# A change to a kernel

A Trainium2 kernel in raw Bass. Each change is traced through the code before it is run; then its result is given, and at the end why.

## The inputs

From the reference program:

~~~python
kernel_name = 'mk_cond_resid_d4_seqx_r8_8c8696'
~~~

The reference program's inputs, by name, type and shape:

~~~text
x: float32 [8, 256, 128]
cond_8: float32 [8, 8]
L0_cond_weight: float32 [8, 128, 128]
L0_cond_mask: float32 [128, 128]
L0_cond_bias: float32 [128]
L1_cond_W_base: float32 [128, 128]
L1_cond_b_base: float32 [128]
L1_cond_As: float32 [8, 16, 128]
L1_cond_Bs: float32 [8, 128, 16]
L2_cond_skill_gate: float32 [8, 128, 512]
L2_cond_skill_up: float32 [8, 128, 512]
L2_cond_skill_down: float32 [8, 512, 128]
L2_cond_shared_gate: float32 [128, 512]
L2_cond_shared_up: float32 [128, 512]
L2_cond_shared_down: float32 [512, 128]
L3_cond_W_up: float32 [8, 256, 128]
L3_cond_b_up: float32 [8, 256]
L3_cond_W_gate: float32 [8, 256, 128]
L3_cond_b_gate: float32 [8, 256]
L3_cond_W_down: float32 [8, 128, 256]
L3_cond_b_down: float32 [8, 128]
~~~

## The kernel

This version passes the check below.

~~~python
from contextlib import ExitStack
import numpy as np
import concourse.bass as bass
from concourse import mybir
F32 = mybir.dt.float32
F32R = mybir.dt.float32r
I32 = mybir.dt.int32
ALU = mybir.AluOpType
ACT = mybir.ActivationFunctionType
AX_X = mybir.AxisListType.X
P = 128
B, S, D = 8, 256, 128
E = 8
RANK = 16
LORA_SCALE = 32.0 / RANK
I_MOE = 512
H_L3 = 256
TOKENS = B * S
PAIR = 2 * S
PAIRS = B // 2
SLAB = 3 * 256
SLAB_GU = 512
HALVES = I_MOE // 256
SLABS_EXPERTS = E * HALVES
SLABS_L3 = E
SHARED_AT = (SLABS_EXPERTS + SLABS_L3) * SLAB
SLABS = SLABS_EXPERTS + SLABS_L3 + HALVES
MOE_LAYER_SCALE = 1.0 / 12
TBLK = D // RANK
UNITS_SHARED = PAIRS * 4
UNITS_ROUTED = B * 4
PREPS = UNITS_ROUTED + B
R0 = UNITS_SHARED
T0 = UNITS_SHARED + UNITS_ROUTED
W_SLOTS = 4
H_SLOTS = 4
DOWN_LAG = 3
ACC_AT = 2
ACC_BIAS = 2
WARM_UP = 6
GU_DVE = 256
GU_DVE_L3 = 128
DVE_ROUNDS = 3
POOL_SUMS = range(2, 4)
OUT_GROUPS = ((0, 1), (1, 2), (4, 5), (2, 3), (3, 4), (5, 6), (6, 7), (7, 8))
DMA = 16
C_BLOCK = 0
C_DELTA = C_BLOCK + E
C_RANK = C_DELTA + RANK
C_IDENT = C_RANK + E
C_COLS = C_IDENT + P
def build(nc, xT, cond, consts, w_l0, lin, vecs, slabs, outT):
    with ExitStack() as ctx:
        def sb(name, shape, dt=F32):
            return ctx.enter_context(nc.sbuf_tensor(name, shape, dt))
        def bank(name):
            return ctx.enter_context(nc.psum_tensor(name, [P, 512], F32))
        def sem(name):
            return ctx.enter_context(nc.semaphore(name))
        w_all = sb("w_all", [P, SLABS * SLAB])
        x_in = sb("x_in", [P, TOKENS])
        cond_sb = sb("cond_sb", [P, B, E])
        const_sb = sb("const_sb", [P, C_COLS])
        w_l0_sb = sb("w_l0_sb", [P, TBLK, P])
        lin_sb = sb("lin_sb", [P, 4, P])
        vec_sb = sb("vec_sb", [P, 2 + 5 * E])
        block_of = const_sb[:, C_BLOCK:C_BLOCK + E]
        delta = const_sb[:, C_DELTA:C_DELTA + RANK]
        rank_e = const_sb[:, C_RANK:C_RANK + E]
        ident = const_sb[:, C_IDENT:C_IDENT + P]
        mask, lora_a, lora_bT, w_baseT = (lin_sb[:, k, :] for k in range(4))
        bias_l0, bias_l1 = vec_sb[:, 0:1], vec_sb[:, 1:2]
        bias_l3 = vec_sb[:, 2:].rearrange("p (k e) -> p k e", e=E)
        cond_blk = sb("cond_blk", [P, B, E])
        cond_row = sb("cond_row", [P, B])
        cond_scaled = sb("cond_scaled", [P, B])
        y_diag = sb("y_diag", [P, B, RANK])
        lora_bw = sb("lora_bw", [P, B, P])
        base_i = sb("base_i", [P, P])
        w0_b = sb("w0_b", [P, B, P])
        r1_b = sb("r1_b", [P, B, P])
        m_b = sb("m_b", [P, B, P])
        c_b = sb("c_b", [P, B])
        x_res = sb("x_res", [P, TOKENS])
        x_hi = sb("x_hi", [P, TOKENS], F32R)
        x_lo = sb("x_lo", [P, TOKENS], F32R)
        top1 = sb("top1", [P, B])
        shifted = sb("shifted", [P, B, E])
        expd = sb("expd", [P, B, E])
        exp_sum = sb("exp_sum", [P, B])
        probs = sb("probs", [P, B, E])
        hit = sb("hit", [P, 2, B, E])
        key = sb("key", [P, B, E])
        first = sb("first", [P, 2, B])
        one_hot = sb("one_hot", [P, 2, B, E])
        rest = sb("rest", [P, B, E])
        top2 = sb("top2", [P, B])
        picked = sb("picked", [P, 2, B, E])
        w_pick = sb("w_pick", [P, 2, B])
        w_sum = sb("w_sum", [P, B])
        w_norm = sb("w_norm", [P, 2, B])
        w_part = sb("w_part", [P, 2, B])
        w_route = sb("w_route", [P, 2 * B])
        slab_at = sb("slab_at", [1, PREPS], I32)
        bias_prod = sb("bias_prod", [P, 5, B, E])
        bias_b = sb("bias_b", [P, 5, B])
        sh_hi = sb("sh_hi", [P, HALVES * SLAB], F32R)
        sh_lo = sb("sh_lo", [P, HALVES * SLAB], F32R)
        w_hi = sb("w_hi", [P, W_SLOTS, SLAB], F32R)
        w_lo = sb("w_lo", [P, W_SLOTS, SLAB], F32R)
        h_act = sb("h_act", [P, 2, 512])
        h_full = sb("h_full", [P, H_SLOTS, 512])
        h_hi = sb("h_hi", [P, H_SLOTS, 512], F32R)
        h_lo = sb("h_lo", [P, H_SLOTS, 512], F32R)
        zeros = sb("zeros", [P, S])
        silu_first = sb("silu_first", [P, 1])
        gate_ps = [bank("gate0"), bank("gate1")]
        up_ps = [bank("up0"), bank("up1")]
        acc_ps = ctx.enter_context(nc.psum_tensor("acc", [P, 2 * 512], F32))
        spare = [bank("spare0"), bank("spare1")]
        last_gate = [gate_ps[1][:, 0:S], gate_ps[0][:, 0:S]]
        last_up = [up_ps[1][:, 0:S], spare[1][:, 0:S]]
        m_banks = [gate_ps[0], up_ps[0], gate_ps[1], up_ps[1]]
        c_banks = [acc_ps[:, 0:512], acc_ps[:, 512:1024]]
        d_small, d_vecs, d_lin, d_w_l0, d_x, d_shared, d_experts, d_l3 = (
            sem(n) for n in ("d_small", "d_vecs", "d_lin", "d_w_l0", "d_x", "d_shared", "d_experts", "d_l3"))
        d_out = sem("d_out")
        dve_step, zeros_ready = sem("dve_step"), sem("zeros_ready")
        scaled_ready, bias_prod_ready = sem("scaled_ready"), sem("bias_prod_ready")
        y_ready, bw_ready = sem("y_ready"), sem("bw_ready")
        w0_sum, lora_sum = sem("w0_sum"), sem("lora_sum")
        w0_ready, r1_ready = sem("w0_ready"), sem("r1_ready")
        m_sum, m_ready = sem("m_sum"), sem("m_ready")
        c_sum = sem("c_sum")
        x2_sum, x2_ready, x2_hi, x2_lo = sem("x2_sum"), sem("x2_ready"), sem("x2_hi"), sem("x2_lo")
        shift_ready, exp_ready, table_ready = sem("shift_ready"), sem("exp_ready"), sem("table_ready")
        sh_hi_ready, sh_lo_ready = sem("sh_hi_ready"), sem("sh_lo_ready")
        gate_ready, up_ready = sem("gate_ready"), sem("up_ready")
        act_done, prod_done = sem("act_done"), sem("prod_done")
        h_hi_done, h_lo_done = sem("h_hi_done"), sem("h_lo_done")
        down_done = sem("down_done")
        acc_read = sem("acc_read")
        gu_hi_done, gu_lo_done, gu_lo2_done = sem("gu_hi_done"), sem("gu_lo_done"), sem("gu_lo2_done")
        wd_hi_done, wd_lo_done = sem("wd_hi_done"), sem("wd_lo_done")
        biased, summed = sem("biased"), sem("summed")
        x3_hi, x3_lo = sem("x3_hi"), sem("x3_lo")
        block = ctx.enter_context(nc.Block())
        def acc(group, n):
            return acc_ps[:, bass.ds((group % 2) * 512, n)]
        def l3_acc(t):
            return (acc(0, S), acc(1, S), spare[0][:, 0:S])[t % 3]
        def slab_of(engine, q):
            return engine.value_load(slab_at[0:1, bass.ds(q, 1)], min_val=0, max_val=SHARED_AT - SLAB)
        def rows(ap, b):
            return ap.unsqueeze(1).to_broadcast([P, b, ap.shape[-1]])
        @block.sync
        def _(sp):
            sp.dma_start(cond_sb[:, :, :], cond.unsqueeze(0).to_broadcast([P, B, E])).then_inc(d_small, DMA)
            sp.dma_start(const_sb[:, :], consts).then_inc(d_small, DMA)
            sp.dma_start(lin_sb[:, :, :], lin).then_inc(d_lin, DMA)
            sp.dma_start(x_in[:, :], xT).then_inc(d_x, DMA)
            sp.dma_start(w_all[:, SHARED_AT:], slabs[:, SHARED_AT:]).then_inc(d_shared, DMA)
            for e in range(E):
                at = slice(e * HALVES * SLAB, (e + 1) * HALVES * SLAB)
                sp.dma_start(w_all[:, at], slabs[:, at]).then_inc(d_experts, DMA)
            for e in range(0, E, 2):
                at = slice((SLABS_EXPERTS + e) * SLAB, (SLABS_EXPERTS + e + 2) * SLAB)
                sp.dma_start(w_all[:, at], slabs[:, at]).then_inc(d_l3, DMA)
            for first_b, after_b in OUT_GROUPS:
                last_b = after_b - 1
                if last_b in POOL_SUMS:
                    sp.wait_ge(summed, last_b - POOL_SUMS[0] + 1)
                else:
                    sp.wait_ge(acc_read, ACC_BIAS + PAIRS + B + last_b + 1)
                at = slice(first_b * S, after_b * S)
                sp.dma_start(outT[:, at], x_in[:, at]).then_inc(d_out, DMA)
            sp.wait_ge(d_out, len(OUT_GROUPS) * DMA)
        @block.tensor
        def _(pe):
            def mm(out, lhsT, rhs, start, stop):
                return nc.tensor.matmul(out, lhsT, rhs, start=start, stop=stop)
            def split_product(out, a_hi, a_lo, b_hi, b_lo, start=True, stop=True):
                mm(out, a_hi, b_hi, start, False)
                mm(out, a_hi, b_lo, False, False)
                return mm(out, a_lo, b_hi, False, stop)
            pe.wait_ge(zeros_ready, 1)
            for _ in range(WARM_UP):
                mm(acc_ps[:, 0:S], zeros[:, 0:P], zeros[:], True, True)
            pe.wait_ge(y_ready, 1)
            pe.wait_ge(d_w_l0, DMA)
            for k in range(2):
                for i in range(4):
                    last = mm(spare[k][:, i * P:(i + 1) * P], w_l0_sb[:, 4 * k + i, :],
                              y_diag[:].rearrange("p b t -> p (b t)"), True, True)
                last.then_inc(w0_sum, 1)
                pe.wait_ge(bw_ready, k + 1)
                mm(gate_ps[k][:], lora_a, lora_bw[:, 4 * k:4 * k + 4, :].rearrange("p b o -> p (b o)"),
                   True, True).then_inc(lora_sum, 1)
            pe.wait_ge(d_vecs, DMA)
            def bias_and_matrix(k):
                pe.wait_ge(r1_ready, k + 1)
                for b in range(4 * k, 4 * k + 4):
                    last = mm(c_banks[k][:, b % 4:b % 4 + 1], r1_b[:, b, :], bias_l0, True, True)
                last.then_inc(c_sum, 1)
                pe.wait_ge(w0_ready, 2)
                for b in range(4 * k, 4 * k + 4):
                    at = (b % 2) * P
                    last = mm(m_banks[b // 2][:, at:at + P], w0_b[:, b, :], r1_b[:, b, :], True, True)
                    if b % 2 == 1:
                        last.then_inc(m_sum, 1)
            bias_and_matrix(0)
            pe.wait_ge(d_x, DMA)
            def x2(p):
                pe.wait_ge(m_ready, p + 1)
                if p >= 2:
                    pe.wait_ge(x2_ready, p - 1)
                for k in range(2):
                    b = 2 * p + k
                    last = mm(spare[p % 2][:, k * S:(k + 1) * S], m_b[:, b, :],
                              x_in[:, b * S:(b + 1) * S], True, True)
                last.then_inc(x2_sum, 1)
            def banks_free(u, first_use):
                if not first_use:
                    pe.wait_ge(act_done, u - 1 if not isinstance(u, int) or u <= T0 + 1 else T0 + 2 * (u - 1 - T0))
                    pe.wait_ge(prod_done, u - 1)
            def shared_up(p, c, first_use=False):
                u = 4 * p + c
                banks_free(u, first_use)
                at = (c // 2) * SLAB + (c % 2) * P
                tok = bass.ds(p * PAIR, PAIR)
                for out, off, done in ((gate_ps[c % 2], 0, gate_ready), (up_ps[c % 2], 256, up_ready)):
                    w = slice(at + off, at + off + P)
                    split_product(out[:], sh_hi[:, w], sh_lo[:, w], x_hi[:, tok], x_lo[:, tok]).then_inc(done, 1)
            def hidden_split(u):
                pe.wait_ge(h_hi_done, u + 1)
                pe.wait_ge(h_lo_done, u + 1)
            def acc_bank_free(group):
                pe.wait_ge(acc_read, group + 1)
            def shared_down(p, c):
                u = 4 * p + c
                hidden_split(u)
                if c == 0:
                    acc_bank_free(p)
                at = (c // 2) * SLAB + SLAB_GU + (c % 2) * P
                w = slice(at, at + P)
                split_product(acc(p, 512), sh_hi[:, w], sh_lo[:, w], h_hi[:, c, :], h_lo[:, c, :],
                              c == 0, c == 3).then_inc(down_done, 1)
            def slab_up(u, q, slot, b):
                banks_free(u, False)
                pe.wait_ge(gu_hi_done, q + 1)
                pe.wait_ge(gu_lo_done, q + 1)
                pe.wait_ge(gu_lo2_done, q + 1)
                tok = bass.ds(b * S, S)
                for out, off, done in ((gate_ps[slot % 2], 0, gate_ready), (up_ps[slot % 2], 256, up_ready)):
                    for c in range(2):
                        w = slice(off + c * P, off + (c + 1) * P)
                        last = split_product(out[:, c * S:(c + 1) * S], w_hi[:, slot, w], w_lo[:, slot, w],
                                             x_hi[:, tok], x_lo[:, tok])
                    last.then_inc(done, 1)
            def slab_down(u, q, slot, out, start, stop):
                hidden_split(u)
                pe.wait_ge(wd_hi_done, q + 1)
                pe.wait_ge(wd_lo_done, q + 1)
                for c in range(2):
                    w = slice(SLAB_GU + c * P, SLAB_GU + (c + 1) * P)
                    h = slice(c * S, (c + 1) * S)
                    last = split_product(out, w_hi[:, slot, w], w_lo[:, slot, w],
                                         h_hi[:, slot, h], h_lo[:, slot, h],
                                         start and c == 0, stop and c == 1)
                last.then_inc(down_done, 1)
            def routed_down(b, j):
                if j == 0:
                    acc_bank_free(PAIRS + b)
                slab_down(R0 + 4 * b + j, 4 * b + j, j, acc(b, S), j == 0, j == 3)
            x2(0)
            bias_and_matrix(1)
            pe.wait_ge(x2_hi, 1)
            pe.wait_ge(x2_lo, 1)
            for c in range(4):
                pe.wait_ge(sh_hi_ready, c // 2 + 1)
                pe.wait_ge(sh_lo_ready, c // 2 + 1)
                if c < 2:
                    pe.wait_ge(m_ready, 2 * (c + 1))
                shared_up(0, c, first_use=c < 2)
                if c + 1 < PAIRS:
                    x2(c + 1)
                if c >= DOWN_LAG:
                    shared_down(0, c - DOWN_LAG)
            with pe.Fori(1, PAIRS) as p:
                pe.wait_ge(x2_hi, p + 1)
                pe.wait_ge(x2_lo, p + 1)
                for c in range(4):
                    shared_up(p, c)
                    shared_down(p if c >= DOWN_LAG else p - 1, (c - DOWN_LAG) % 4)
            for j in range(4):
                slab_up(R0 + j, j, j, 0)
                if j < DOWN_LAG:
                    shared_down(PAIRS - 1, 4 + j - DOWN_LAG)
                else:
                    routed_down(0, j - DOWN_LAG)
            with pe.Fori(1, B) as b:
                for j in range(4):
                    slab_up(R0 + 4 * b + j, 4 * b + j, j, b)
                    routed_down(b if j >= DOWN_LAG else b - 1, (j - DOWN_LAG) % 4)
            def l3_down(t):
                if t < 2:
                    acc_bank_free(PAIRS + B + t)
                elif t >= 3:
                    pe.wait_ge(acc_read, ACC_BIAS + PAIRS + B + t - 2)
                slab_down(T0 + t, UNITS_ROUTED + t, t % 4, l3_acc(t), True, True)
            def last_gate_up():
                t = B - 1
                q = UNITS_ROUTED + t
                banks_free(T0 + t, False)
                pe.wait_ge(gu_hi_done, q + 1)
                pe.wait_ge(gu_lo_done, q + 1)
                pe.wait_ge(gu_lo2_done, q + 1)
                tok = slice(t * S, (t + 1) * S)
                for c in range(2):
                    if c == 1:
                        pe.wait_ge(act_done, T0 + 2 * t)
                    for out, off, done in ((last_gate[c], 0, gate_ready), (last_up[c], 256, up_ready)):
                        w = slice(off + c * P, off + (c + 1) * P)
                        split_product(out, w_hi[:, t % 4, w], w_lo[:, t % 4, w],
                                      x_hi[:, tok], x_lo[:, tok]).then_inc(done, 1)
            def last_down():
                t = B - 1
                pe.wait_ge(acc_read, ACC_BIAS + PAIRS + B + t - 2)
                pe.wait_ge(wd_hi_done, PREPS)
                pe.wait_ge(wd_lo_done, PREPS)
                for c in range(2):
                    pe.wait_ge(h_hi_done, T0 + t + 1 + c)
                    pe.wait_ge(h_lo_done, T0 + t + 1 + c)
                    w = slice(SLAB_GU + c * P, SLAB_GU + (c + 1) * P)
                    h = slice(c * S, (c + 1) * S)
                    last = split_product(l3_acc(t), w_hi[:, t % 4, w], w_lo[:, t % 4, w],
                                         h_hi[:, t % 4, h], h_lo[:, t % 4, h], c == 0, c == 1)
                last.then_inc(down_done, 1)
            for t in range(B):
                pe.wait_ge(x3_hi, t + 1)
                pe.wait_ge(x3_lo, t + 1)
                if t == B - 1:
                    last_gate_up()
                else:
                    slab_up(T0 + t, UNITS_ROUTED + t, t % 4, t)
                if t < DOWN_LAG:
                    routed_down(B - 1, 4 + t - DOWN_LAG)
                else:
                    l3_down(t - DOWN_LAG)
            for t in range(B - DOWN_LAG, B - 1):
                l3_down(t)
            last_down()
        @block.scalar
        def _(act):
            act.dma_start(w_l0_sb[:, :, :], w_l0).then_inc(d_w_l0, DMA)
            act.dma_start(vec_sb[:, :], vecs).then_inc(d_vecs, DMA)
            act.wait_ge(shift_ready, 1)
            nc.scalar.activation(expd[:], shifted[:], ACT.Exp).then_inc(exp_ready, 1)
            act.wait_ge(d_shared, DMA)
            for k in range(HALVES):
                at = slice(k * SLAB, (k + 1) * SLAB)
                nc.scalar.activation(sh_hi[:, at], w_all[:, SHARED_AT + k * SLAB:SHARED_AT + (k + 1) * SLAB],
                                     ACT.Copy).then_inc(sh_hi_ready, 1)
            def x2(p):
                act.wait_ge(x2_sum, p + 1)
                act.wait_ge(acc_read, p // 2 + 1)
                for b in (2 * p, 2 * p + 1):
                    last = nc.scalar.activation(x_res[:, b * S:(b + 1) * S],
                                                spare[p % 2][:, (b % 2) * S:(b % 2 + 1) * S],
                                                ACT.Identity, bias=c_b[:, b:b + 1])
                last.then_inc(x2_ready, 1)
                act.wait_ge(x2_ready, p + 1)
                at = slice(p * PAIR, (p + 1) * PAIR)
                nc.scalar.activation(x_hi[:, at], x_res[:, at], ACT.Copy).then_inc(x2_hi, 1)
            x2(0)
            def gelu(u, k):
                act.wait_ge(gate_ready, u + 1)
                if not (isinstance(u, int) and u < 2):
                    act.wait_ge(prod_done, u - 1)
                nc.scalar.activation(h_act[:, k, :], gate_ps[k][:], ACT.Gelu_apprx_tanh).then_inc(act_done, 1)
            def round_h(u, slot):
                act.wait_ge(prod_done, u + 1)
                if not (isinstance(u, int) and u < H_SLOTS):
                    act.wait_ge(down_done, u + 1 - H_SLOTS)
                nc.scalar.activation(h_hi[:, slot, :], h_full[:, slot, :], ACT.Copy).then_inc(h_hi_done, 1)
            def round_gate_up(q):
                slot = q % 4 if isinstance(q, int) else q[1]
                q = q if isinstance(q, int) else q[0]
                at = act.value_load(slab_at[0:1, bass.ds(q, 1)], min_val=0, max_val=SHARED_AT - SLAB)
                if not (isinstance(q, int) and q < 4):
                    act.wait_ge(up_ready, q + R0 - 3)
                nc.scalar.activation(w_hi[:, slot, 0:SLAB_GU], w_all[:, bass.ds(at, SLAB_GU)],
                                     ACT.Copy).then_inc(gu_hi_done, 1)
            def round_down(q):
                slot = q % 4 if isinstance(q, int) else q[1]
                q = q if isinstance(q, int) else q[0]
                at = act.value_load(slab_at[0:1, bass.ds(q, 1)], min_val=0, max_val=SHARED_AT - SLAB)
                if not (isinstance(q, int) and q < 4):
                    act.wait_ge(down_done, q + R0 - 3)
                nc.scalar.activation(w_hi[:, slot, SLAB_GU:], w_all[:, bass.ds(at + SLAB_GU, SLAB - SLAB_GU)],
                                     ACT.Copy).then_inc(wd_hi_done, 1)
            gelu(0, 0)
            for c in range(1, 4):
                x2(c)
                gelu(c, c % 2)
                round_h(c - 1, c - 1)
            with act.Fori(1, PAIRS - 1) as p:
                for c in range(4):
                    gelu(4 * p + c, c % 2)
                    round_h(4 * p + c - 1, (c - 1) % 4)
            act.wait_ge(table_ready, 1)
            act.wait_ge(d_experts, E * DMA)
            for c in range(4):
                u = 4 * (PAIRS - 1) + c
                gelu(u, u % 2)
                round_h(u - 1, (u - 1) % 4)
                if c >= 1:
                    round_gate_up(c - 1)
                if c == 3:
                    round_down(0)
            def routed_batch(b, static):
                for j in range(4):
                    u = R0 + 4 * b + j
                    gelu(u, j % 2)
                    round_h(u - 1, (j - 1) % 4)
                    round_gate_up(4 * b + j + 3 if static else (4 * b + j + 3, (j + 3) % 4))
                    round_down(4 * b + j + 1 if static else (4 * b + j + 1, (j + 1) % 4))
            routed_batch(0, True)
            act.wait_ge(d_l3, E // 2 * DMA)
            with act.Fori(1, B) as b:
                routed_batch(b, False)
            def add_bias(t):
                act.wait_ge(down_done, T0 + t + 1)
                act.wait_ge(acc_read, ACC_BIAS + PAIRS + B + t)
                nc.scalar.activation(x_in[:, t * S:(t + 1) * S], l3_acc(t), ACT.Identity,
                                     bias=bias_b[:, 4, t:t + 1]).then_inc(acc_read, 1)
            nc.scalar.activation(silu_first[:], cond_sb[:, 0, 0:1], ACT.Silu)
            for t in range(B - 1):
                u = T0 + t
                act.wait_ge(gate_ready, u + 1)
                act.wait_ge(prod_done, u - 1)
                for c in range(2):
                    nc.scalar.activation(h_act[:, t % 2, c * S:(c + 1) * S],
                                         gate_ps[t % 2][:, c * S:(c + 1) * S], ACT.Silu,
                                         bias=bias_b[:, c, t:t + 1]).then_inc(act_done, 1)
                round_h(u - 1, (u - 1) % 4)
                if UNITS_ROUTED + t + 3 < PREPS:
                    round_gate_up(UNITS_ROUTED + t + 3)
                if t == DVE_ROUNDS:
                    act.wait_ge(wd_hi_done, UNITS_ROUTED + 1 + DVE_ROUNDS)
                if DVE_ROUNDS <= t < B - 2:
                    round_down(UNITS_ROUTED + t + 1)
            t = B - 1
            u = T0 + t
            act.wait_ge(prod_done, u - 1)
            for c in range(2):
                act.wait_ge(gate_ready, u + 1 + c)
                nc.scalar.activation(h_act[:, t % 2, c * S:(c + 1) * S], last_gate[c], ACT.Silu,
                                     bias=bias_b[:, c, t:t + 1]).then_inc(act_done, 1)
                if c == 0:
                    add_bias(2)
                    round_h(u - 1, (u - 1) % 4)
                    round_down(PREPS - 1)
            add_bias(3)
            act.wait_ge(down_done, u + 1 - H_SLOTS)
            for c in range(2):
                act.wait_ge(prod_done, u + 1 + c)
                h = slice(c * S, (c + 1) * S)
                nc.scalar.activation(h_hi[:, t % 4, h], h_full[:, t % 4, h], ACT.Copy).then_inc(h_hi_done, 1)
        @block.gpsimd
        def _(pool):
            pool.wait_ge(scaled_ready, 1)
            pool.wait_ge(d_lin, DMA)
            for k in range(2):
                bb = slice(4 * k, 4 * k + 4)
                nc.gpsimd.tensor_tensor(lora_bw[:, bb], rows(lora_bT, 4),
                                        cond_scaled[:, bb].unsqueeze(2).to_broadcast([P, 4, P]),
                                        ALU.mult).then_inc(bw_ready, 1)
            pool.wait_ge(d_shared, DMA)
            for k in range(HALVES):
                at = slice(k * SLAB, (k + 1) * SLAB)
                pool.wait_ge(sh_hi_ready, k + 1)
                nc.gpsimd.tensor_tensor(sh_lo[:, at], w_all[:, SHARED_AT + k * SLAB:SHARED_AT + (k + 1) * SLAB],
                                        sh_hi[:, at].bitcast(F32), ALU.subtract).then_inc(sh_lo_ready, 1)
            for p in range(1, PAIRS):
                pool.wait_ge(x2_hi, p + 1)
                at = slice(p * PAIR, (p + 1) * PAIR)
                nc.gpsimd.tensor_tensor(x_lo[:, at], x_res[:, at], x_hi[:, at].bitcast(F32),
                                        ALU.subtract).then_inc(x2_lo, 1)
            pool.wait_ge(table_ready, 1)
            pool.wait_ge(d_vecs, DMA)
            for k in range(5):
                nc.gpsimd.tensor_tensor(bias_prod[:, k], rows(bias_l3[:, k], B), one_hot[:, 0],
                                        ALU.mult).then_inc(bias_prod_ready, 1)
            def lo_down(q, slot):
                at = pool.value_load(slab_at[0:1, bass.ds(q, 1)], min_val=0, max_val=SHARED_AT - SLAB)
                pool.wait_ge(wd_hi_done, q + 1)
                nc.gpsimd.tensor_tensor(w_lo[:, slot, SLAB_GU:], w_all[:, bass.ds(at + SLAB_GU, SLAB - SLAB_GU)],
                                        w_hi[:, slot, SLAB_GU:].bitcast(F32), ALU.subtract).then_inc(wd_lo_done, 1)
            def lo_gate_up(q, slot, split=GU_DVE):
                at = pool.value_load(slab_at[0:1, bass.ds(q, 1)], min_val=0, max_val=SHARED_AT - SLAB)
                pool.wait_ge(gu_hi_done, q + 1)
                n = SLAB_GU - split
                nc.gpsimd.tensor_tensor(w_lo[:, slot, split:SLAB_GU], w_all[:, bass.ds(at + split, n)],
                                        w_hi[:, slot, split:SLAB_GU].bitcast(F32),
                                        ALU.subtract).then_inc(gu_lo2_done, 1)
            def lo_x3(b):
                pool.wait_ge(x3_hi, b + 1)
                at = bass.ds(b * S, S)
                nc.gpsimd.tensor_tensor(x_lo[:, at], x_res[:, at], x_hi[:, at].bitcast(F32),
                                        ALU.subtract).then_inc(x3_lo, 1)
            pool.wait_ge(table_ready, 1)
            pool.wait_ge(d_experts, E * DMA)
            for q in range(3):
                lo_gate_up(q, q)
            lo_down(0, 0)
            for q in range(4):
                lo_gate_up(q + 3, (q + 3) % 4)
                lo_down(q + 1, (q + 1) % 4)
            pool.wait_ge(d_l3, E // 2 * DMA)
            with pool.Fori(1, B) as b:
                for j in range(4):
                    lo_gate_up(4 * b + j + 3, (j + 3) % 4)
                    lo_down(4 * b + j + 1, (j + 1) % 4)
                    if j == 3:
                        lo_x3(b - 1)
            for q in range(UNITS_ROUTED + 1, PREPS):
                if q + 2 < PREPS:
                    lo_gate_up(q + 2, (q + 2) % 4, GU_DVE_L3)
                lo_down(q, q % 4)
                if q == UNITS_ROUTED + 4:
                    lo_x3(B - 1)
            for t in POOL_SUMS:
                pool.wait_ge(acc_read, ACC_BIAS + PAIRS + B + t + 1)
                at = slice(t * S, (t + 1) * S)
                nc.gpsimd.tensor_tensor(x_in[:, at], x_in[:, at], x_res[:, at], ALU.add).then_inc(summed, 1)
        @block.vector
        def _(dve):
            V = nc.vector
            steps = [0]
            def then(ins):
                steps[0] += 1
                ins.then_inc(dve_step, 1)
                dve.wait_ge(dve_step, steps[0])
            def over_e(ap):
                return ap.unsqueeze(2).to_broadcast([P, B, E])
            def choose():
                then(V.tensor_tensor(hit[:, 0], cond_sb[:], over_e(top1[:]), ALU.is_equal))
                then(V.tensor_tensor(key[:], hit[:, 0], rows(rank_e, B), ALU.mult))
                then(V.tensor_reduce(first[:, 0], key[:], AX_X, ALU.max))
                then(V.tensor_tensor(one_hot[:, 0], rows(rank_e, B), over_e(first[:, 0]), ALU.is_equal))
            def choose_second():
                then(V.scalar_tensor_tensor(rest[:], one_hot[:, 0], -3.0e38, cond_sb[:], ALU.mult, ALU.add))
                then(V.tensor_reduce(top2[:], rest[:], AX_X, ALU.max))
                then(V.tensor_tensor(hit[:, 1], rest[:], over_e(top2[:]), ALU.is_equal))
                then(V.tensor_tensor(key[:], hit[:, 1], rows(rank_e, B), ALU.mult))
                then(V.tensor_reduce(first[:, 1], key[:], AX_X, ALU.max))
                then(V.tensor_tensor(one_hot[:, 1], rows(rank_e, B), over_e(first[:, 1]), ALU.is_equal))
            def weigh():
                dve.wait_ge(exp_ready, 1)
                then(V.tensor_reduce(exp_sum[:], expd[:], AX_X, ALU.add))
                then(V.reciprocal(exp_sum[:], exp_sum[:]))
                then(V.tensor_tensor(probs[:], expd[:], over_e(exp_sum[:]), ALU.mult))
                then(V.tensor_tensor(picked[:].rearrange("p k b e -> p k (b e)"),
                                     one_hot[:].rearrange("p k b e -> p k (b e)"),
                                     rows(probs[:].rearrange("p b e -> p (b e)"), 2), ALU.mult))
                then(V.tensor_reduce(w_pick[:], picked[:], AX_X, ALU.add))
            def normalise():
                then(V.tensor_tensor(w_sum[:], w_pick[:, 0], w_pick[:, 1], ALU.add))
                then(V.reciprocal(w_sum[:], w_sum[:]))
                then(V.tensor_tensor(w_norm[:], w_pick[:], rows(w_sum[:], 2), ALU.mult))
                then(V.tensor_scalar(w_part[:], w_norm[:], 1.0 - MOE_LAYER_SCALE, None, ALU.mult))
                then(V.scalar_tensor_tensor(w_route[:].rearrange("p (b k) -> p k b", k=2), w_norm[:],
                                            MOE_LAYER_SCALE, w_part[:], ALU.mult, ALU.add))
            def tabulate():
                table = slab_at[0:1, 0:UNITS_ROUTED].rearrange("p (b k h) -> p k b h", k=2, h=HALVES)
                for k in range(2):
                    for h in range(HALVES):
                        V.tensor_scalar(table[:, k, :, h], first[0:1, k], -float(HALVES * SLAB),
                                        float((E * HALVES + h) * SLAB), ALU.mult, ALU.add)
                V.tensor_scalar(slab_at[0:1, UNITS_ROUTED:], first[0:1, 0], -float(SLAB),
                                float((SLABS_EXPERTS + E) * SLAB), ALU.mult, ALU.add).then_inc(table_ready, 1)
            def choose_biases():
                then(V.tensor_reduce(bias_b[:], bias_prod[:], AX_X, ALU.add))
            V.memset(zeros[:], 0.0).then_inc(zeros_ready, 1)
            dve.wait_ge(d_small, 2 * DMA)
            then(V.tensor_tensor(cond_blk[:], cond_sb[:], rows(block_of, B), ALU.mult))
            then(V.tensor_reduce(cond_row[:], cond_blk[:], AX_X, ALU.add))
            V.tensor_tensor(y_diag[:], cond_row[:].unsqueeze(2).to_broadcast([P, B, RANK]),
                            rows(delta, B), ALU.mult).then_inc(y_ready, 1)
            V.tensor_scalar(cond_scaled[:], cond_row[:], LORA_SCALE, None, ALU.mult).then_inc(scaled_ready, 1)
            then(V.tensor_reduce(top1[:], cond_sb[:], AX_X, ALU.max))
            V.tensor_tensor(shifted[:], cond_sb[:], over_e(top1[:]), ALU.subtract).then_inc(shift_ready, 1)
            choose()
            dve.wait_ge(d_lin, DMA)
            then(V.tensor_tensor(base_i[:], ident, w_baseT, ALU.add))
            for k in range(2):
                dve.wait_ge(w0_sum, k + 1)
                kk = slice(4 * k, 4 * k + 4)
                V.tensor_tensor(
                    w0_b[:].rearrange("o b (k t) -> o k b t", t=RANK)[:, kk],
                    spare[k][:].rearrange("o (k b t) -> o k b t", k=4, t=RANK),
                    mask.rearrange("o (k t) -> o k t", t=RANK)[:, kk].unsqueeze(2).to_broadcast([P, 4, B, RANK]),
                    ALU.mult).then_inc(w0_ready, 1)
                dve.wait_ge(lora_sum, k + 1)
                V.tensor_tensor(r1_b[:, 4 * k:4 * k + 4, :], gate_ps[k][:].rearrange("c (b o) -> c b o", b=4),
                                rows(base_i[:], 4), ALU.add).then_inc(r1_ready, 1)
            dve.wait_ge(r1_ready, 2)
            dve.wait_ge(d_vecs, DMA)
            for k in range(PAIRS):
                if k % 2 == 0:
                    dve.wait_ge(c_sum, k // 2 + 1)
                    V.tensor_scalar(c_b[:, 2 * k:2 * k + 4], c_banks[k // 2][:, 0:4], bias_l1, None,
                                    ALU.add).then_inc(acc_read, 1)
                dve.wait_ge(m_sum, k + 1)
                bb = slice(2 * k, 2 * k + 2)
                V.tensor_tensor(m_b[:, bb, :],
                                m_banks[k][:, 0:2 * P].rearrange("c (b o) -> c b o", b=2),
                                r1_b[:, bb, :], ALU.add).then_inc(m_ready, 1)
                if k == 1:
                    choose_second()
                if k == 2:
                    dve.wait_ge(x2_hi, 1)
                    V.tensor_tensor(x_lo[:, 0:PAIR], x_res[:, 0:PAIR], x_hi[:, 0:PAIR].bitcast(F32),
                                    ALU.subtract).then_inc(x2_lo, 1)
            tabulate()
            def lo_h(u, slot):
                dve.wait_ge(h_hi_done, u + 1)
                V.tensor_tensor(h_lo[:, slot, :], h_full[:, slot, :], h_hi[:, slot, :].bitcast(F32),
                                ALU.subtract).then_inc(h_lo_done, 1)
            def full_slot_free(u):
                if not (isinstance(u, int) and u < H_SLOTS):
                    dve.wait_ge(h_lo_done, u + 1 - H_SLOTS)
            def product(u, slot, weight=None):
                k = slot % 2
                full_slot_free(u)
                dve.wait_ge(act_done, u + 1)
                dve.wait_ge(up_ready, u + 1)
                if weight is None:
                    ins = V.tensor_tensor(h_full[:, slot, :], h_act[:, k, :], up_ps[k][:], ALU.mult)
                else:
                    ins = V.scalar_tensor_tensor(h_full[:, slot, :], h_act[:, k, :], weight, up_ps[k][:],
                                                 ALU.mult, ALU.mult)
                ins.then_inc(prod_done, 1)
            def add_acc(group, n, down):
                at = group * n
                dve.wait_ge(down_done, down)
                V.tensor_tensor(x_res[:, bass.ds(at, n)], acc(group, n), x_res[:, bass.ds(at, n)],
                                ALU.add).then_inc(acc_read, 1)
            def round_x3(b):
                dve.wait_ge(acc_read, ACC_BIAS + PAIRS + b + 1)
                at = bass.ds(b * S, S)
                V.tensor_copy(x_hi[:, at], x_res[:, at]).then_inc(x3_hi, 1)
            def lo_gate_up(q, slot, at=None, split=GU_DVE):
                if at is None:
                    at = slab_of(dve, q)
                dve.wait_ge(gu_hi_done, q + 1)
                V.tensor_tensor(w_lo[:, slot, 0:split], w_all[:, bass.ds(at, split)],
                                w_hi[:, slot, 0:split].bitcast(F32), ALU.subtract).then_inc(gu_lo_done, 1)
            product(0, 0)
            for c in range(1, 4):
                product(c, c)
                lo_h(c - 1, c - 1)
                if c == 1:
                    weigh()
                if c == 2:
                    normalise()
                if c == 3:
                    dve.wait_ge(bias_prod_ready, 5)
                    choose_biases()
            def shared_pair(p, last):
                for c in range(4):
                    u = 4 * p + c
                    product(u, c)
                    lo_h(u - 1, (c - 1) % 4)
                    if c == ACC_AT:
                        add_acc(p - 1, PAIR, 4 * p)
                    if last and c >= 1:
                        lo_gate_up(c - 1, c - 1)
            with dve.Fori(1, PAIRS - 1) as p:
                shared_pair(p, False)
            dve.wait_ge(table_ready, 1)
            dve.wait_ge(d_experts, E * DMA)
            shared_pair(PAIRS - 1, True)
            def routed_batch(b, start):
                for j in range(4):
                    u = R0 + 4 * b + j
                    product(u, j, w_route[:, bass.ds(2 * b + j // 2, 1)])
                    lo_h(u - 1, (j - 1) % 4)
                    if j == ACC_AT:
                        if start:
                            add_acc(PAIRS - 1, PAIR, R0)
                        else:
                            add_acc(b - 1, S, R0 + 4 * b)
                    if j == 3 and not start:
                        round_x3(b - 1)
                    lo_gate_up(4 * b + j + 3, (j + 3) % 4)
            routed_batch(0, True)
            dve.wait_ge(d_l3, E // 2 * DMA)
            with dve.Fori(1, B) as b:
                routed_batch(b, False)
            def round_down(q, at):
                dve.wait_ge(wd_hi_done, q)
                dve.wait_ge(down_done, q + R0 - 3)
                V.tensor_copy(w_hi[:, q % 4, SLAB_GU:],
                              w_all[:, bass.ds(at + SLAB_GU, SLAB - SLAB_GU)]).then_inc(wd_hi_done, 1)
            l3_at = {}
            def l3_slab(q):
                if q not in l3_at:
                    l3_at[q] = slab_of(dve, q)
                return l3_at[q]
            def finish(t):
                dve.wait_ge(down_done, T0 + t + 1)
                at = slice(t * S, (t + 1) * S)
                V.scalar_tensor_tensor(x_in[:, at], l3_acc(t), bias_b[:, 4, t:t + 1], x_res[:, at],
                                       ALU.add, ALU.add).then_inc(acc_read, 1)
            for t in range(B - 1):
                u = T0 + t
                dve.wait_ge(up_ready, u + 1)
                full_slot_free(u)
                for c in range(2):
                    dve.wait_ge(act_done, T0 + 2 * t + c + 1)
                    at = slice(c * S, (c + 1) * S)
                    last = V.scalar_tensor_tensor(h_full[:, t % 4, at], up_ps[t % 2][:, at],
                                                  bias_b[:, 2 + c, t:t + 1], h_act[:, t % 2, at],
                                                  ALU.add, ALU.mult)
                last.then_inc(prod_done, 1)
                if t < DVE_ROUNDS:
                    l3_slab(UNITS_ROUTED + t + 1)
                if UNITS_ROUTED + t + 3 < PREPS:
                    l3_slab(UNITS_ROUTED + t + 3)
                lo_h(u - 1, (u - 1) % 4)
                if t < DVE_ROUNDS:
                    round_down(UNITS_ROUTED + t + 1, l3_slab(UNITS_ROUTED + t + 1))
                if t == ACC_AT:
                    add_acc(B - 1, S, T0)
                if t == ACC_AT + 1:
                    round_x3(B - 1)
                if 4 <= t < 4 + POOL_SUMS[0]:
                    finish(t - 4)
                if UNITS_ROUTED + t + 3 < PREPS:
                    q = UNITS_ROUTED + t + 3
                    lo_gate_up(q, q % W_SLOTS, l3_slab(q), GU_DVE_L3)
            t = B - 1
            u = T0 + t
            full_slot_free(u)
            for c in range(2):
                dve.wait_ge(act_done, T0 + 2 * t + c + 1)
                dve.wait_ge(up_ready, u + 1 + c)
                at = slice(c * S, (c + 1) * S)
                V.scalar_tensor_tensor(h_full[:, t % 4, at], last_up[c], bias_b[:, 2 + c, t:t + 1],
                                       h_act[:, t % 2, at], ALU.add, ALU.mult).then_inc(prod_done, 1)
                if c == 0:
                    lo_h(u - 1, (u - 1) % 4)
            dve.wait_ge(acc_read, ACC_BIAS + PAIRS + B + 4)
            finish(4)
            for c in range(2):
                dve.wait_ge(h_hi_done, u + 1 + c)
                h = slice(c * S, (c + 1) * S)
                V.tensor_tensor(h_lo[:, t % 4, h], h_full[:, t % 4, h], h_hi[:, t % 4, h].bitcast(F32),
                                ALU.subtract).then_inc(h_lo_done, 1)
            for t in range(5, B):
                finish(t)
def constants():
    p = np.arange(P)
    c = np.zeros((P, C_COLS), np.float32)
    c[:, C_BLOCK:C_BLOCK + E] = p[:, None] // RANK == np.arange(E)
    c[:, C_DELTA:C_DELTA + RANK] = p[:, None] % RANK == np.arange(RANK)
    c[:, C_RANK:C_RANK + E] = E - np.arange(E)
    c[:, C_IDENT:] = np.eye(P)
    return c
def kernel(x, cond_8, L0_cond_weight, L0_cond_mask, L0_cond_bias, L1_cond_W_base, L1_cond_b_base,
           L1_cond_As, L1_cond_Bs, L2_cond_skill_gate, L2_cond_skill_up, L2_cond_skill_down,
           L2_cond_shared_gate, L2_cond_shared_up, L2_cond_shared_down, L3_cond_W_up, L3_cond_b_up,
           L3_cond_W_gate, L3_cond_b_gate, L3_cond_W_down, L3_cond_b_down):
    import concourse.bacc as bacc
    from concourse.bass_utils import run_bass_kernel_spmd
    a = np.asarray
    cat = np.concatenate
    def moe_slabs(gate, up, down):
        n = gate.shape[0]
        cols = [w.reshape(n, D, HALVES, 256).transpose(1, 0, 2, 3) for w in (gate, up)]
        rows = down.reshape(n, HALVES, 2, P, D).transpose(3, 0, 1, 2, 4).reshape(P, n, HALVES, 2 * D)
        return cat([*cols, rows], axis=3).reshape(P, n * HALVES * SLAB)
    up3, gate3 = (a(w).transpose(2, 0, 1) for w in (L3_cond_W_up, L3_cond_W_gate))
    down3 = a(L3_cond_W_down).transpose(2, 0, 1).reshape(2, P, E, D).transpose(1, 2, 0, 3).reshape(P, E, 2 * D)
    slabs = cat([
        moe_slabs(a(L2_cond_skill_gate), a(L2_cond_skill_up), a(L2_cond_skill_down)),
        cat([up3, gate3, down3], axis=2).reshape(P, E * SLAB),
        moe_slabs(a(L2_cond_shared_gate)[None], a(L2_cond_shared_up)[None], a(L2_cond_shared_down)[None]),
    ], axis=1)
    w_l0 = a(L0_cond_weight).reshape(E, D, TBLK, RANK).transpose(0, 3, 2, 1).reshape(P, TBLK, D)
    lin = np.stack([a(L0_cond_mask), a(L1_cond_As).reshape(P, D),
                    a(L1_cond_Bs).transpose(0, 2, 1).reshape(P, D), a(L1_cond_W_base).T], axis=1)
    chunks = [a(v).reshape(E, 2, P).transpose(2, 1, 0).reshape(P, 2 * E) for v in (L3_cond_b_up, L3_cond_b_gate)]
    vecs = cat([a(L0_cond_bias)[:, None], a(L1_cond_b_base)[:, None], *chunks, a(L3_cond_b_down).T], axis=1)
    data = {
        "xT": a(x).transpose(2, 0, 1).reshape(P, TOKENS), "cond": a(cond_8), "consts": constants(),
        "w_l0": w_l0, "lin": lin, "vecs": vecs, "slabs": slabs,
    }
    data = {k: np.ascontiguousarray(v) for k, v in data.items()}
    nc = bacc.Bacc("TRN2", target_bir_lowering=False, num_devices=1)
    args = {k: nc.dram_tensor(k, v.shape, F32, kind="ExternalInput").ap() for k, v in data.items()}
    outT = nc.dram_tensor("outT", (P, TOKENS), F32, kind="ExternalOutput").ap()
    build(nc, outT=outT, **args)
    r = run_bass_kernel_spmd(nc, [data], core_ids=[0])
    got = r.results[0]["outT"]
    return np.ascontiguousarray(got.reshape(P, B, S).transpose(1, 2, 0))
~~~

## The check

Each version is built for the chip and then run in the instruction-level simulator with its race detector on. The run must end, and the outputs must be finite and agree with the reference within bounds. A version can fail by a data race, a semaphore race, a deadlock, NaN or inf, wrong values, a read of memory that it has not written, or a refusal by the build. The simulator fills memory that was never written with NaN and refuses most reads of bytes that still belong to an earlier tile.

## Change 1, to the kernel above

~~~diff
--- before.py
+++ after.py
@@ -113,7 +113,7 @@
         h_hi = sb("h_hi", [P, H_SLOTS, 512], F32R)
         h_lo = sb("h_lo", [P, H_SLOTS, 512], F32R)
         zeros = sb("zeros", [P, S])
-        silu_first = sb("silu_first", [P, 1])
+        table_first = sb("table_first", [P, 2])
         gate_ps = [bank("gate0"), bank("gate1")]
         up_ps = [bank("up0"), bank("up1")]
         acc_ps = ctx.enter_context(nc.psum_tensor("acc", [P, 2 * 512], F32))
@@ -122,12 +122,12 @@
         last_up = [up_ps[1][:, 0:S], spare[1][:, 0:S]]
         m_banks = [gate_ps[0], up_ps[0], gate_ps[1], up_ps[1]]
         c_banks = [acc_ps[:, 0:512], acc_ps[:, 512:1024]]
-        d_small, d_vecs, d_lin, d_w_l0, d_x, d_shared, d_experts, d_l3 = (
-            sem(n) for n in ("d_small", "d_vecs", "d_lin", "d_w_l0", "d_x", "d_shared", "d_experts", "d_l3"))
+        d_small, d_vecs, d_lin, d_w_l0, d_w_l0b, d_x, d_shared, d_experts, d_l3 = (
+            sem(n) for n in ("d_small", "d_vecs", "d_lin", "d_w_l0", "d_w_l0b", "d_x", "d_shared", "d_experts", "d_l3"))
         d_out = sem("d_out")
         dve_step, zeros_ready = sem("dve_step"), sem("zeros_ready")
         scaled_ready, bias_prod_ready = sem("scaled_ready"), sem("bias_prod_ready")
-        y_ready, bw_ready = sem("y_ready"), sem("bw_ready")
+        y_ready, bw_ready, bw_ready2 = sem("y_ready"), sem("bw_ready"), sem("bw_ready2")
         w0_sum, lora_sum = sem("w0_sum"), sem("lora_sum")
         w0_ready, r1_ready = sem("w0_ready"), sem("r1_ready")
         m_sum, m_ready = sem("m_sum"), sem("m_ready")
@@ -157,7 +157,10 @@
         def _(sp):
             sp.dma_start(cond_sb[:, :, :], cond.unsqueeze(0).to_broadcast([P, B, E])).then_inc(d_small, DMA)
             sp.dma_start(const_sb[:, :], consts).then_inc(d_small, DMA)
+            sp.dma_start(w_l0_sb[:, 0:4, :], w_l0[:, 0:4, :]).then_inc(d_w_l0, DMA)
             sp.dma_start(lin_sb[:, :, :], lin).then_inc(d_lin, DMA)
+            sp.dma_start(w_l0_sb[:, 4:8, :], w_l0[:, 4:8, :]).then_inc(d_w_l0b, DMA)
+            sp.dma_start(vec_sb[:, :], vecs).then_inc(d_vecs, DMA)
             sp.dma_start(x_in[:, :], xT).then_inc(d_x, DMA)
             sp.dma_start(w_all[:, SHARED_AT:], slabs[:, SHARED_AT:]).then_inc(d_shared, DMA)
             for e in range(E):
@@ -187,13 +190,13 @@
             for _ in range(WARM_UP):
                 mm(acc_ps[:, 0:S], zeros[:, 0:P], zeros[:], True, True)
             pe.wait_ge(y_ready, 1)
-            pe.wait_ge(d_w_l0, DMA)
             for k in range(2):
+                pe.wait_ge((d_w_l0, d_w_l0b)[k], DMA)
                 for i in range(4):
                     last = mm(spare[k][:, i * P:(i + 1) * P], w_l0_sb[:, 4 * k + i, :],
                               y_diag[:].rearrange("p b t -> p (b t)"), True, True)
                 last.then_inc(w0_sum, 1)
-                pe.wait_ge(bw_ready, k + 1)
+                pe.wait_ge((bw_ready, bw_ready2)[k], 1)
                 mm(gate_ps[k][:], lora_a, lora_bw[:, 4 * k:4 * k + 4, :].rearrange("p b o -> p (b o)"),
                    True, True).then_inc(lora_sum, 1)
             pe.wait_ge(d_vecs, DMA)
@@ -274,6 +277,7 @@
                 slab_down(R0 + 4 * b + j, 4 * b + j, j, acc(b, S), j == 0, j == 3)
             x2(0)
             bias_and_matrix(1)
+            x2(1)
             pe.wait_ge(x2_hi, 1)
             pe.wait_ge(x2_lo, 1)
             for c in range(4):
@@ -282,8 +286,8 @@
                 if c < 2:
                     pe.wait_ge(m_ready, 2 * (c + 1))
                 shared_up(0, c, first_use=c < 2)
-                if c + 1 < PAIRS:
-                    x2(c + 1)
+                if c + 2 < PAIRS:
+                    x2(c + 2)
                 if c >= DOWN_LAG:
                     shared_down(0, c - DOWN_LAG)
             with pe.Fori(1, PAIRS) as p:
@@ -352,10 +356,9 @@
             last_down()
         @block.scalar
         def _(act):
-            act.dma_start(w_l0_sb[:, :, :], w_l0).then_inc(d_w_l0, DMA)
-            act.dma_start(vec_sb[:, :], vecs).then_inc(d_vecs, DMA)
             act.wait_ge(shift_ready, 1)
             nc.scalar.activation(expd[:], shifted[:], ACT.Exp).then_inc(exp_ready, 1)
+            nc.scalar.activation(table_first[:, 0:1], cond_sb[:, 0, 0:1], ACT.Gelu_apprx_tanh)
             act.wait_ge(d_shared, DMA)
             for k in range(HALVES):
                 at = slice(k * SLAB, (k + 1) * SLAB)
@@ -373,6 +376,7 @@
                 at = slice(p * PAIR, (p + 1) * PAIR)
                 nc.scalar.activation(x_hi[:, at], x_res[:, at], ACT.Copy).then_inc(x2_hi, 1)
             x2(0)
+            x2(1)
             def gelu(u, k):
                 act.wait_ge(gate_ready, u + 1)
                 if not (isinstance(u, int) and u < 2):
@@ -401,7 +405,8 @@
                                      ACT.Copy).then_inc(wd_hi_done, 1)
             gelu(0, 0)
             for c in range(1, 4):
-                x2(c)
+                if c + 1 < PAIRS:
+                    x2(c + 1)
                 gelu(c, c % 2)
                 round_h(c - 1, c - 1)
             with act.Fori(1, PAIRS - 1) as p:
@@ -434,7 +439,7 @@
                 act.wait_ge(acc_read, ACC_BIAS + PAIRS + B + t)
                 nc.scalar.activation(x_in[:, t * S:(t + 1) * S], l3_acc(t), ACT.Identity,
                                      bias=bias_b[:, 4, t:t + 1]).then_inc(acc_read, 1)
-            nc.scalar.activation(silu_first[:], cond_sb[:, 0, 0:1], ACT.Silu)
+            nc.scalar.activation(table_first[:, 1:2], cond_sb[:, 0, 0:1], ACT.Silu)
             for t in range(B - 1):
                 u = T0 + t
                 act.wait_ge(gate_ready, u + 1)
@@ -471,11 +476,9 @@
         def _(pool):
             pool.wait_ge(scaled_ready, 1)
             pool.wait_ge(d_lin, DMA)
-            for k in range(2):
-                bb = slice(4 * k, 4 * k + 4)
-                nc.gpsimd.tensor_tensor(lora_bw[:, bb], rows(lora_bT, 4),
-                                        cond_scaled[:, bb].unsqueeze(2).to_broadcast([P, 4, P]),
-                                        ALU.mult).then_inc(bw_ready, 1)
+            nc.gpsimd.tensor_tensor(lora_bw[:, 4:8], rows(lora_bT, 4),
+                                    cond_scaled[:, 4:8].unsqueeze(2).to_broadcast([P, 4, P]),
+                                    ALU.mult).then_inc(bw_ready2, 1)
             pool.wait_ge(d_shared, DMA)
             for k in range(HALVES):
                 at = slice(k * SLAB, (k + 1) * SLAB)
@@ -593,6 +596,10 @@
             V.tensor_tensor(shifted[:], cond_sb[:], over_e(top1[:]), ALU.subtract).then_inc(shift_ready, 1)
             choose()
             dve.wait_ge(d_lin, DMA)
+            dve.wait_ge(scaled_ready, 1)
+            V.tensor_tensor(lora_bw[:, 0:4], rows(lora_bT, 4),
+                            cond_scaled[:, 0:4].unsqueeze(2).to_broadcast([P, 4, P]),
+                            ALU.mult).then_inc(bw_ready, 1)
             then(V.tensor_tensor(base_i[:], ident, w_baseT, ALU.add))
             for k in range(2):
                 dve.wait_ge(w0_sum, k + 1)
~~~

### Trace

1. The diff, in order.
- `silu_first [P,1]` becomes `table_first [P,2]`, SBUF.
- New semaphores `d_w_l0b` and `bw_ready2`.
- SP issues `w_l0_sb[:, 0:4]` (`d_w_l0`), `w_l0_sb[:, 4:8]` (`d_w_l0b`) and `vec_sb` (`d_vecs`). The two ACT DMAs go.
- PE waits per k on `(d_w_l0, d_w_l0b)[k]` and `(bw_ready, bw_ready2)[k]`.
- PE issues `x2(1)` straight after `bias_and_matrix(1)`. Inside the c loop it now issues `x2(c + 2)`, touching `spare[0/1]` and `x2_sum`.
- ACT gains a dummy Gelu, and `x2(1)` before `gelu(0, 0)`. The loop runs `x2(c + 1)` for c=1,2.
- The Silu dummy writes column 1.
- Pool computes only `lora_bw[:, 4:8]`. DVE computes `lora_bw[:, 0:4]` after `choose()`.

2. Space. Large buffers in bytes per partition: `w_all` 79872, `x_in` with the three x copies 32768, `sh_hi/lo` 12288, `w_hi/lo` 24576, `h_act` 4096, `h_full/hi/lo` 24576, `zeros` 1024. Linear stage: `cond_sb` 256, consts 640, `w_l0_sb` 4096, `lin_sb` 2048, `vec_sb` 168, `cond_blk` 256, the two cond rows 64, `y_diag` 512, `lora_bw` 4096, `base_i` 512, three matrices 12288, `c_b` 32. The routing and bias tables add 4864. That makes 209032 before the dummy and 209040 with `table_first`. About 208 KiB can be used, so it fits with about 3,800 bytes left.

3. Weight DMAs. PE k=0 reads `w_l0_sb[:, 0..3]` and waits for `d_w_l0` at 16. k=1 reads 4..7 and waits for `d_w_l0b` at 16. Each semaphore has one DMA, so 16 means all of its bytes have landed (the Trainium skill's DMA page states this). The two slices cover TBLK=8. `d_vecs` still gets one increment of 16, and PE, DVE and Pool wait for it before reading `vec_sb`. ACT reads no `vec_sb` directly. Nothing is lost with the removed ACT DMAs.

4. `lora_bw`. DVE reads `cond_scaled`, its own earlier output, behind `dve.wait_ge(scaled_ready, 1)`, and `lora_bT` behind `d_lin`. Shapes are [P,4,128] on both inputs, all SBUF from partition 0, f32. It raises `bw_ready` to 1, which PE's k=0 wait needs. Pool writes 4:8 and raises `bw_ready2`. One producer per semaphore and disjoint bytes. Could DVE block before this? It waits only on `d_small` and `d_lin`, so no cycle with PE forms.

5. Dummy Gelu. It reads `cond_sb[:, 0, 0:1]`. ACT has passed `act.wait_ge(shift_ready, 1)`, whose producer sits behind DVE's `dve.wait_ge(d_small, 2 * DMA)`; the data is there. The output column has no reader, and the Silu uses the other column.

6. PE `x2(1)`, bank `spare[1]`. The previous reader is DVE's `w0_b` for k=1. PE passed `pe.wait_ge(w0_ready, 2)` in `bias_and_matrix(0)`. It reads `m_b` 2 and 3 behind `m_ready` 2. `x2(2)` then writes `spare[0]` behind `x2_ready` 1, and `x2(3)` writes `spare[1]` behind `x2_ready` 2. Both cover ACT's reads of those banks.

7. ACT `x2(1)` waits for `x2_sum` 2 and `acc_read` 1//2+1 = 1. DVE's k=0 raises `acc_read` to 1 after writing `c_b[:, 0:4]`, which covers b=2,3. `x2(2)` and `x2(3)` wait for `acc_read` 2, after `c_b[:, 4:8]`. Biases are in place.

8. Does the new order deadlock? PE runs x2(0), matrices 4-7, x2(1), then waits for `x2_hi` 1. ACT runs x2(0), x2(1), gelu(0). PE then runs up(0), x2(2), up(1), x2(3), up(2) (needs `act_done` 1, `prod_done` 1). ACT runs x2(2), gelu(1), round_h(0), x2(3), gelu(2). Every wait has a producer not behind it. DVE at k=2 waits for `x2_hi` 1, given by ACT's x2(0). It proceeds. The counts end at 4 for `x2_sum`, `x2_ready` and `x2_hi`.

9. `x2_lo` has two producers. DVE increments it for pair 0 at `if k == 2: dve.wait_ge(x2_hi, 1)` ... `.then_inc(x2_lo, 1)`. Pool increments it for pairs 1 to 3 behind `pool.wait_ge(x2_hi, p + 1)`. PE reads pair 0 behind `pe.wait_ge(x2_lo, 1)`. What keeps Pool's p=1 increment behind DVE's?
- Old order: PE issued x2(1) after its wait for `x2_lo` 1, and only x2(1) leads to `x2_hi` 2. So Pool's p=1 always followed DVE's increment.
- New order: PE's `x2(1)` stands before `pe.wait_ge(x2_lo, 1)`. It needs only `m_ready` 2. ACT's `x2(1)` needs `x2_sum` 2 and `acc_read` 1, then raises `x2_hi` to 2. Pool's p=1 then needs only `x2_hi` 2 and its own finished `sh_lo` work.

DVE meanwhile, after `m_ready` 2, still has the six steps of `choose_second()`, then `c_sum` 2, `c_b`, `m_sum` 3 and an `m_b` add, before its pair 0 subtract. None of these precedes Pool's p=1 through any wait.

10. Follow it. Pool may finish pair 1 and raise `x2_lo` to 1 while DVE has not written `x_lo[:, 0:512]`. PE's wait for 1 passes on Pool's increment. Then `shared_up(0, 0)` waits `m_ready` 2, which comes before DVE's subtract (that one comes after `m_ready` 3), and the `sh_*_ready` counts, which say nothing of DVE. PE would read `x_lo` pair 0 unwritten. The later `x2_lo` p+1 waits have a count 2 that needs both pair 0 and pair 1, unless pair 2 overtakes; x2(2) is itself issued after PE's first wait, but that wait no longer proves DVE's increment. In the timed run DVE may well come first, since Pool has two 768-column subtractions earlier, yet nothing orders it.

11. Other shared semaphores. `acc_read` in this phase comes only from DVE, and its later handovers are unchanged. `prod_done`, `act_done` and `gate_ready` each have a single engine.

12. Weighing. Space, new DMAs, the `lora_bw` split, banks and progress hold. The one fault is `x2_lo`: two engines increment it unordered, and PE's wait for 1 can be met by either. This is on the printed order of every build. The same gap leaves PE's read of `x_lo` pair 0 unordered with DVE's write, but the first form met is the ambiguous wait. The forecast is a semaphore race report, with a data race as the second possibility.

Verdict before the run: it fails with a semaphore race (chance of passing: 10 in 100).

### Result

The version failed with a semaphore race.

~~~text
SemaphoreRace: Pool (I-1612) increments semaphore 127:x2_lo from 1 to 2 and is not ordered after PE (I-144)'s wait for it >= 1, which can be met by DVE (I-2297) (incremented it to 1) and also by this update: on hardware the wait may pass after either.
~~~

## Trying a fix

Step 9 found this fault: Pool's pair 1 subtract (I-1612) takes `x2_lo` from 1 to 2, unordered after DVE's pair 0 subtract (I-2297) or PE's wait for 1 (I-144). Pool can be made to follow DVE's increment; a wait ahead of its loop supplies that and keeps the early `x2(1)`.

~~~diff
--- before.py
+++ after.py
@@ -486,4 +486,5 @@
                 nc.gpsimd.tensor_tensor(sh_lo[:, at], w_all[:, SHARED_AT + k * SLAB:SHARED_AT + (k + 1) * SLAB],
                                         sh_hi[:, at].bitcast(F32), ALU.subtract).then_inc(sh_lo_ready, 1)
+            pool.wait_ge(x2_lo, 1)
             for p in range(1, PAIRS):
                 pool.wait_ge(x2_hi, p + 1)
~~~

Only DVE can now meet the first count, and every Pool increment is ordered after it, so PE's wait for 1 proves pair 0. DVE's subtract needs `x2_hi` 1 and `m_sum` 3, both given without Pool's pair 1, so no cycle forms. Space and counts stay the same. The remaining risk is a second fault hidden by the first; `lora_bw`, the spare banks and `acc_read` recount cleanly. Chance of passing: 91 in 100.

The patched version passed the check.

The run confirms that nothing unordered can meet PE's wait for `x2_lo` 1 any more; the patched version was not run on a chip. The patch cures the fault but adds more order than needed: Pool's pair 1 subtract uses none of pair 0's bytes, yet now waits for DVE's, so that overlap is given up. PE's and ACT's early `x2(1)` stay. The printed lines show no second place to mend.

## Why change 1 failed

The deciding rule lies behind the message: for a `>=` wait, an increment that it did not count but that could also meet it must be ordered after the wait, or after the increments that it counted. Before the change, the wait for `x2_lo` 1 stood ahead of the matmul that led to Pool's increment.

A chip could be harmed. The Trainium skill's overview says engines run in parallel and synchronize only through semaphores, so a late DVE would let PE multiply `x_lo` pair 0 before it is written. How often that would happen on a chip was not measured.

The trace in hindsight. The forecast was right, by the right cause. Step 9 decided it, finding that PE's `x2(1)` had moved ahead of the wait.

Step 4 is false in "It waits only on `d_small` and `d_lin`": DVE also waits there on `scaled_ready` and `dve_step`, both from its own instructions, so no cycle follows. The space sum recounts to 209040 and about 3,800 bytes left.

Step 10's "unless pair 2 overtakes" can be closed from the code: before the loop PE passes `prod_done` 1, and DVE issues `product(0, 0)` after its pair 0 subtract.

The result settles the ambiguous wait, and shows DVE first in that run. The data race named second was not reported.

To carry over. When an instruction is issued earlier, past a wait on a counted semaphore, follow what it releases: if that chain reaches a second engine incrementing the same semaphore, the moved-past wait may have been all that ordered the two increments.
